# A change to a kernel

A Trainium2 kernel in raw Bass. Each change is traced through the code before it is run; then its result is given, and at the end why.

## The inputs

From the reference program:

~~~python
kernel_name = 'mk_macaron_d1_jaxref_r8_10a83b'
~~~

The reference program's inputs, by name, type and shape:

~~~text
L0_attn_x: float32 [16, 512, 128]
L0_attn_Wq: float32 [128, 128]
L0_attn_bq: float32 [128]
L0_attn_Wk: float32 [128, 128]
L0_attn_bk: float32 [128]
L0_attn_Wv: float32 [128, 128]
L0_attn_bv: float32 [128]
L0_attn_Wo: float32 [128, 128]
L0_attn_bo: float32 [128]
L0_attn_rel_emb: float32 [511, 8]
L0_ffn_ln_gamma: float32 [128]
L0_ffn_ln_beta: float32 [128]
L0_ffn_router_w: float32 [8, 128]
L0_ffn_gate_up_w: float32 [8, 768, 128]
L0_ffn_down_w: float32 [8, 128, 384]
L0_ffn_shared_gate_up_w: float32 [256, 128]
L0_ffn_shared_down_w: float32 [128, 128]
~~~

## The kernel

This version passes the check below. Parts that the changes do not touch are left out, as marked.

~~~python
from contextlib import ExitStack
import numpy as np
import concourse.bass as bass
from concourse import mybir
F32 = mybir.dt.float32
F32R = mybir.dt.float32r
BF16 = mybir.dt.bfloat16
I32 = mybir.dt.int32
U32 = mybir.dt.uint32
ALU = mybir.AluOpType
ACT = mybir.ActivationFunctionType
AX = mybir.AxisListType.X
P = 128
D = 128
B, L = 16, 512
TOK = B * L
NT = TOK // P
JT = L // P
NB = NT // JT
E, FF, SFF = 8, 384, 128
TOPK = 2
FC = FF // P
TR = 2 * P
REG = TOK + TR
ET = (TOPK * TOK) // TR + E
DX = D + 1
NPAD = (TR // P) * E
SPARE = NPAD + (TR // P) * (ET - (TOPK * TOK) // TR)
JP = 2 * JT
H, HD = 16, 8
MAXLEN = 256
LN_EPS = 1e-5
A8 = 8
NQ = L // A8
GT = 16
NG = NQ // GT
RELW = L + NQ - 1
KEYS32 = L // 32
REC = 3 * L
RING = 3
NPAIR = 3
BANKS = 2 * NPAIR
NS = 4
AHEAD = 2
VAT = (5, 13)
XT = 14
class Sems:
    def __init__(self, nc, ctx, prefix):
        self.nc, self.ctx, self.prefix, self.made = nc, ctx, prefix, {}
    def __call__(self, name):
        if name not in self.made:
            self.made[name] = self.ctx.enter_context(self.nc.semaphore(f"{self.prefix}_{name}"))
        return self.made[name]
def wait(eng, *pairs):
    pairs = [(s, v) for s, v in pairs if not (isinstance(v, int) and v <= 0)]
    for _, v in pairs:
        if not isinstance(v, int):
            eng.compute_val(v)
    for s, v in pairs:
        eng.wait_ge(s, v)
class Step:
    def __init__(self, lap, r):
        self.i, self.r = lap, r
    def n(self, off=0):
        return self.i * 4 + (self.r + off)
    def slot(self, off=0, ring=4):
        return (self.r + off) % ring
    def lap(self, off=0):
        return self.i + (self.r + off) // 4
    def pairs(self, off):
        return self.i * 2 + ((self.r + off) // 2 + 1)
    def pair(self, off):
        return (self.r + off) // 2 % 2
    def on(self, off, count):
        return not isinstance(self.i, int) or 0 <= self.n(off) < count
# ... lines 76 to 83 left out
class Chain:
    def __init__(self, eng, sem, base):
        self.eng, self.sem, self.base, self.k = eng, sem, base, 0
    def __call__(self, ins, hold=True):
        ins.then_inc(self.sem, 1)
        self.k += 1
        if hold:
            wait(self.eng, (self.sem, self.base + self.k))
def flat(ap):
    return ap.rearrange("p a b -> p (a b)")
def build(nc, T):
    with ExitStack() as top:
        def sb(ctx, name, shape, dt=F32):
            return ctx.enter_context(nc.sbuf_tensor(name, shape, dt))
        def ps(ctx, name, shape):
            return ctx.enter_context(nc.psum_tensor(name, shape, F32))
        def dram(name, shape):
            return nc.dram_tensor(name, shape, F32).ap()
        XR = sb(top, "residual", [P, NT, D])
# ... lines 103 to 113 left out
        K = dict(nc=nc, T=T, sb=sb, ps=ps, XR=XR, ident=ident, mhalf=mhalf, eps=eps, k1e=k1e, ke2=ke2, gam=gam, bet=bet, xd=xd, yd=yd,
                 rec=rec, otd=otd)
        with nc.semaphore("load_in") as s_in, nc.semaphore("load_c") as s_c, nc.Block() as block:
            @block.sync
            def _(sp):
                xv = T["x"].rearrange("(n p) d -> p n d", p=P)
                for q in range(4):
                    sp.dma_start(XR[:, 16 * q:16 * q + 16, :], xv[:, 16 * q:16 * q + 16, :]).then_inc(s_in, 16)
                sp.wait_ge(s_in, 64)
            @block.scalar
            def _(act):
                act.dma_start(ident[:], T["ident"]).then_inc(s_c, 16)
                act.dma_start(gam[:], T["gamma"]).then_inc(s_c, 16)
                act.dma_start(bet[:], T["beta"]).then_inc(s_c, 16)
                act.wait_ge(s_c, 48)
            @block.vector
            def _(dve):
                for dst, value in ((mhalf, -0.5), (eps, LN_EPS), (k1e, 1.0 + LN_EPS), (ke2, LN_EPS * LN_EPS)):
                    nc.vector.memset(dst[:], value)
        ffn(K, "f1", False)
        attention(K)
        ffn(K, "f2", True)
def ffn(K, tag, last):
    nc, sb = K["nc"], K["sb"]
    with ExitStack() as c:
        R = dict(
            DD=sb(c, tag + "_pdiff", [P, NT]),
# ... lines 141 to 152 left out
def dispatch(K, tag, R, add_attention):
    nc, T, sb, ps, XR, ident, gam, bet, mhalf, k1e, ke2, xd = (
        K[k] for k in ("nc", "T", "sb", "ps", "XR", "ident", "gam", "bet", "mhalf", "k1e", "ke2", "xd"))
    DD, run, Wh, Wl, Wd = (R[k] for k in ("DD", "run", "Wh", "Wl", "Wd"))
    tag = tag + "d"
    WCH = E * 2 * FF // NB
    with ExitStack() as c:
# ... lines 160 to 177 left out
        M = [sb(c, f"{tag}_M{q}", [P, JP, E], BF16) for q in range(2)]
# ... lines 179 to 186 left out
        psR = ps(c, tag + "_psR", [P, L])
# ... lines 188 to 195 left out
        S = Sems(nc, c, tag)
# ... lines 197 to 204 left out
        KA, KC, KD, KE = 8, JT, 18, 8
        NW = 10 + 2 * add_attention
        block = c.enter_context(nc.Block())
        @block.sync
        def _(sp):
            for dst, src in ((rT, "routerT"), (w8, "w8"), (erow, "erow"), (tri, "tri"), (ones, "ones"),
                             (sgT, "shG"), (suT, "shU"), (sdT, "shD")):
                sp.dma_start(dst[:], T[src]).then_inc(s_w, 16)
            sp.dma_start(run[:], T["erow"]).then_inc(s_w, 16)
            sp.dma_start(tid[:], T["tid"]).then_inc(s_w, 16)
            if add_attention:
                sp.dma_start(wo[:], T["WoT"]).then_inc(s_w, 16)
                sp.dma_start(bo[:], T["bo"]).then_inc(s_w, 16)
            sp.dma_start(Wf[:], T["WguT"]).then_inc(s_wf, 16)
            sp.dma_start(Wd[:], T["WdT"]).then_inc(s_wf, 16)
            if add_attention:
                def emit(st_):
                    if st_.on(0, NB):
                        wait(sp, (s_o, st_.n(-3)))
                        sp.dma_start(Os[st_.slot()][:], K["otd"][bass.ds(st_.n(), 1), :, :].rearrange(
                            "a p n -> (a p) n")).then_inc(s_os[st_.slot()], 16)
                run_steps(sp, 0, NB, 4, NB, emit)
            sp.wait_ge(s_wf, 32)
        @block.gpsimd
        def _(pool):
            tt = nc.gpsimd.tensor_tensor
            pool.wait_ge(s_w, 16 * NW)
            def emit(s):
                if s.on(0, NB):
                    wait(pool, (s_A, KA * s.n(1)))
                    tt(ve[:], mv[s.slot()][:, :, 1], k1e[:], ALU.mult).then_inc(s_rs, 1)
                    wait(pool, (s_rs, 3 * s.n() + 1))
                    tt(vf[:], ve[:], ke2[:], ALU.add).then_inc(s_rs, 1)
                    wait(pool, (s_rs, 3 * s.n() + 2), (s_C, KC * s.n(-3)))
                    tt(rs[s.slot()][:], vf[:], mhalf[:], ALU.pow).then_inc(s_rs, 1)
                if s.on(-3, NB):
                    wait(pool, (s_nb, s.n(-2)), (s_id, TOPK * s.n(-2)), (s_E, KE * s.pairs(-3)))
                if s.on(-2, NB):
                    wait(pool, (s_C, KC * s.n(-1)))
                    for k in range(TOPK):
                        nc.gpsimd.tensor_copy(n0[k][s.slot(-2)][:, :, D].bitcast(U32),
                                              tid[:, k, bass.ds(JT * s.n(-2), JT)]).then_inc(s_id, 1)
                if s.on(-3, NB):
                    q = s.slot(-3)
                    for j in range(JT):
                        for k in range(TOPK):
                            at = s.slot(-3, 2) * JT + j
                            pool.indirect_dma_start(
                                xd, bass.IndirectOffsetOnAxis(idx[s.pair(-3)][:, k, at:at + 1], 0),
                                n0[k][q][:, j, :], None).then_inc(s_sc[q], 16)
            run_steps(pool, 0, NB + 3, 4, NB, emit)
            for q in range(4):
                pool.wait_ge(s_sc[q], 16 * TOPK * JT * (NB // 4))
        @block.vector
        def _(dve):
# ... lines 260 to 263 left out
            def bc(col):
                return col.unsqueeze(2).broadcast_to([P, JP, E])
            w8b = w8[:].unsqueeze(1).broadcast_to([P, JP, E])
            def emit(s):
                route = s.r % 2 == 1 and s.on(-3, NB)
                if add_attention and s.on(0, NB):
                    x = XR[:, bass.ds(JT * s.n(), JT), :]
                    wait(dve, (s_o, s.n(1)))
                    tt(x, x, psE[:], ALU.add).then_inc(s_oa, 1)
                    wait(dve, (s_oa, s.n(1)))
# ... lines 274 to 302 left out
                if s.on(-2, NB):
                    wait(dve, (s_sg, s.n(-1)), (s_dn, s.n(-3)))
                    tt(h[s.slot(-2, 2)][:], psU[:], sg[s.slot(-2, 2)][:], ALU.mult).then_inc(s_h, 1)
                if route:
                    m1 = v[:, 3, :]
# ... lines 308 to 311 left out
                    def pick(m, out):
                        ch(nc.vector.reduce_max(m, pr[:], AX))
                        ch(tt(eq[:], pr[:], bc(m), ALU.is_equal))
                        ch(tt(eq[:], eq[:], w8b, ALU.mult))
                        ch(nc.vector.reduce_max(v[:, 5, :], eq[:], AX))
                        ch(tt(out, eq[:], bc(v[:, 5, :]), ALU.is_equal))
# ... lines 318 to 324 left out
                if s.on(-3, NB):
                    x = XR[:, bass.ds(JT * s.n(-3), JT), :]
                    wait(dve, (s_dn, s.n(-2)))
                    nc.vector.scalar_tensor_tensor(out=x, in0=psY[:], scalar=0.5, in1=x,
                                                   op0=ALU.mult, op1=ALU.add).then_inc(s_add, 1)
                if route:
                    ce = Chain(dve, s_E, KE * (s.pairs(-3) - 1))
# ... lines 332 to 342 left out
        def _(act):
            act.wait_ge(s_wf, 32)
            def emit(s):
                if s.r % 2 == 1 and s.on(-3, NB):
                    wait(act, (s_D, KD * (s.pairs(-3) - 1) + 2))
                    nc.scalar.activation(ez[:], z[:], ACT.Exp).then_inc(s_ex, 1)
                if s.on(-1, NB):
                    q = s.slot(-1, 2)
                    wait(act, (s_tp, s.n()), (s_gu, s.n(-2)))
                    nc.scalar.activation(nT[q][:], psT[:], ACT.Identity, bias=bet[:], scale=gam[:]).then_inc(s_nT, 1)
                    q4 = s.slot(-1)
                    wait(act, (s_C, KC * s.n()))
                    nc.scalar.activation(n0[1][q4][:, :, 0:D], n0[0][q4][:, :, 0:D], ACT.Copy).then_inc(s_nb, 1)
                if s.on(-1, NB):
                    wait(act, (s_gu, s.n()), (s_h, s.n(-2)))
                    nc.scalar.activation(sg[q][:], psG[:], ACT.Silu).then_inc(s_sg, 1)
                if s.on(0, NB):
                    w = bass.ds(WCH * s.n(), WCH)
                    nc.scalar.activation(Wh[:, w], Wf[:, w], ACT.Copy).then_inc(s_hi, 1)
            run_steps(act, 0, NB + 2, 4, NB, emit)
        @block.tensor
        def _(pe):
            pe.wait_ge(s_w, 16 * NW)
            pe.wait_ge(s_bf, 2)
            def emit(s):
                if s.on(-1, NB):
                    q4, q = s.slot(-1), s.slot(-1, 2)
                    wait(pe, (s_C, KC * s.n()), (s_nT, s.n(-1)))
                    for j in range(JT):
                        t = nc.tensor.transpose(psT[:, j * P:(j + 1) * P], n0[0][q4][:, j, 0:D], ident[:])
                    t.then_inc(s_tp, 1)
                    wait(pe, (s_nT, s.n()), (s_D, KD * (s.pairs(-1) - 2)))
                    for j in range(JT):
                        at = (q * JT + j) * E
                        t = nc.tensor.matmul(psL[s.pair(-1)][:, at:at + E], nT[q][:, j * P:(j + 1) * P], rT[:],
                                             start=True, stop=True)
                    t.then_inc(s_lg, 1)
                    wait(pe, (s_sg, s.n(-1)), (s_h, s.n(-1)))
                    nc.tensor.matmul(psG[:], sgT[:], nT[q][:], start=True, stop=True)
                    nc.tensor.matmul(psU[:], suT[:], nT[q][:], start=True, stop=True).then_inc(s_gu, 1)
                if s.on(-2, NB):
                    q = s.slot(-2, 2)
                    wait(pe, (s_h, s.n(-1)), (s_add, s.n(-2)))
                    for j in range(JT):
                        t = nc.tensor.matmul(psY[:, j, :], h[q][:, j * P:(j + 1) * P], sdT[:], start=True, stop=True)
                    t.then_inc(s_dn, 1)
                if s.r % 2 == 1 and s.on(-3, NB):
                    m = M[s.pair(-3)]
                    wait(pe, (s_D, KD * s.pairs(-3)), (s_E, KE * (s.pairs(-3) - 1)))
                    nc.tensor.matmul(psR[:, 0:JP * E], trib[:], flat(m[:]), start=True, stop=False,
                                     skip_group_check=True)
                    for j in range(JP):
                        r = nc.tensor.matmul(psR[:, (j + 1) * E:(JP + 1) * E], onesb[:],
                                             m[:, j:j + 1, :].broadcast_to([P, JP - j, E]), start=False,
                                             stop=j == JP - 1, skip_group_check=True)
                    r.then_inc(s_rk, 1)
                if add_attention and s.on(1, NB):
                    oproj(s, 1)
            def oproj(s, off):
                q = s.slot(off)
                wait(pe, (s_os[q], 16 * (s.lap(off) + 1)), (s_oa, s.n(off)))
                nc.tensor.matmul(psE[:], ones[0:1, :], bo[:].unsqueeze(1).broadcast_to([1, JT, D]), start=True,
                                 stop=False, skip_group_check=True)
                for j in range(JT):
                    t = nc.tensor.matmul(psE[:, j, :], Os[q][:, j * P:(j + 1) * P], wo[:], start=False,
                                         stop=j == JT - 1, skip_group_check=True)
                t.then_inc(s_o, 1)
            if add_attention:
                oproj(Step(0, 0), 0)
            run_steps(pe, 0, NB + 2, 8, NB - 4 * add_attention, emit)
def tile_map(K, tag, R):
    nc, T, sb, xd = (K[k] for k in ("nc", "T", "sb", "xd"))
    DD, G1, G2, run, tab = (R[k] for k in ("DD", "G1", "G2", "run", "tab"))
    tag = tag + "m"
    with ExitStack() as c:
        erow = sb(c, tag + "_erow", [P, E])
        part = sb(c, tag + "_part", [P, 1])
# ... lines 420 to 431 left out
        S = Sems(nc, c, tag)
# ... lines 433 to 435 left out
        def _(sp):
            for dst, src in ((erow, "erow"), (part, "part"), (lower, "lower"), (tau, "tau"), (sto, "spareto")):
                sp.dma_start(dst[:], T[src]).then_inc(s_w, 16)
            sp.wait_ge(s_sp, 2)
            sp.dma_start(xd[E * REG:, :].rearrange("(c p) d -> p c d", p=P), spare[:, NPAD:, :]).then_inc(s_x, 16)
            sp.wait_ge(s_x, 16)
        @block.scalar
        def _(act):
            nc.scalar.activation(e2[:], DD[:], ACT.Exp).then_inc(s_a, 1)
        @block.gpsimd
        def _(pool):
            nc.gpsimd.memset(spare[:], 0.0).then_inc(s_sp, 1)
            pool.wait_ge(s_sp, 2)
            pool.wait_ge(s_v, 2 * (TR // P))
            for g in range(TR // P):
                for e in range(E):
                    pool.indirect_dma_start(xd, bass.IndirectOffsetOnAxis(pad[:, g, e:e + 1], 0), spare[:, g * E + e, :],
                                            None                                            ).then_inc(s_p, 16)
            pool.wait_ge(s_p, 16 * E * (TR // P))
        @block.vector
        def _(dve):
            ch = Chain(dve, s_v, 0)
            tt, ts = nc.vector.tensor_tensor, nc.vector.tensor_scalar
            cnt, tf, incl = (a[:, k, :] for k in range(3))
            dve.wait_ge(s_w, 80)
            dve.wait_ge(s_sp, 1)
            nc.vector.tensor_copy(spare[:, :, D].bitcast(U32), sto[:]).then_inc(s_sp, 1)
            for g in range(TR // P):
                ch(ts(a[:, 5, :], run[:], part[:], float(g * P), ALU.add, ALU.add))
                ch(nc.vector.tensor_copy(pad[:, g, :], a[:, 5, :]))
            ch(tt(cnt, run[:], erow[:], ALU.subtract))
            ch(ts(ti[:, 0, :], cnt, float(TR - 1), None, ALU.add))
            ch(ts(ti[:, 1, :], ti[:, 0, :], TR.bit_length() - 1, None, ALU.logical_shift_right))
            ch(nc.vector.tensor_copy(tf, ti[:, 1, :]))
            ch(tt(m[:], lower[:], tf.unsqueeze(1).broadcast_to([P, E, E]), ALU.mult))
            ch(nc.vector.reduce_sum(incl, m[:], AX))
            dve.wait_ge(s_a, 1)
            ch(ts(sh[:], e2[:], 1.0, None, ALU.add))
            ch(nc.vector.reciprocal(G2[:], sh[:]))
            ch(ts(G1[:], G2[:], 0.5, None, ALU.mult))
            ch(tt(G2[:], G1[:], e2[:], ALU.mult))
            ex, nb, ok, t0, t1, t2 = (tv[:, k, :] for k in range(6))
            ch(tt(cm[:], tau[:].unsqueeze(2).broadcast_to([1, ET, E]),
                  incl[0:1, :].unsqueeze(1).broadcast_to([1, ET, E]), ALU.is_ge))
            ch(nc.vector.reduce_sum(ex, cm[:], AX))
            ch(tt(cm[:], cm[:], tf[0:1, :].unsqueeze(1).broadcast_to([1, ET, E]), ALU.mult))
            ch(nc.vector.reduce_sum(nb, cm[:], AX))
            ch(ts(ok, ex, float(E), None, ALU.is_lt))
            ch(tt(t0, ex, ok, ALU.mult))
            ch(nc.vector.tensor_copy(tab[:, 0, :], t0))
            ch(ts(t1, ex, float(REG // TR), None, ALU.mult))
            ch(tt(t2, tau[:], nb, ALU.subtract))
            ch(tt(t1, t1, t2, ALU.add))
            ch(ts(t0, tau[:], float(E * REG // TR - (TOPK * TOK) // TR), None, ALU.add))
            ch(tt(t1, t1, t0, ALU.subtract))
            ch(tt(t1, t1, ok, ALU.mult))
            ch(tt(t2, t1, t0, ALU.add))
            ch(nc.vector.tensor_copy(tab[:, 1, :], t2))
def experts(K, tag, R):
    nc, sb, ps, ident, gam, bet, xd, yd = (K[k] for k in ("nc", "sb", "ps", "ident", "gam", "bet", "xd", "yd"))
    tab, Wh, Wl, Wd = (R[k] for k in ("tab", "Wh", "Wl", "Wd"))
    tag = tag + "x"
    NS = TR // P
    with ExitStack() as c:
# ... lines 500 to 514 left out
        S = Sems(nc, c, tag)
# ... lines 516 to 520 left out
        LOOP = (4, ET - 4)
        def expert(eng, s, off):
            return eng.value_load(tab[0:1, 0, bass.ds(s.n(off), 1)], min_val=0, max_val=E - 1)
        @block.sync
        def _(sp):
            def load(s, off):
                q = s.slot(off)
                row = sp.value_load(tab[0:1, 1, bass.ds(s.n(off), 1)], min_val=0, max_val=(E * REG + (SPARE - NPAD) * P) // TR - 1)
                wait(sp, (s_tx, s.n(off - 3)), (s_to, s.n(off - 3)))
                sp.dma_start(Xs[q][:], xd[bass.ds(row * TR, TR), :].rearrange("(g p) d -> p g d", p=P)
                             ).then_inc(s_ld[q], 16)
            for k in range(2):
                load(Step(0, k), 0)
            def emit(s):
                if s.on(2, ET):
                    load(s, 2)
            run_steps(sp, 0, ET, *LOOP, emit)
        @block.gpsimd
        def _(pool):
            nc.gpsimd.memset(none[:], 0).then_inc(s_no, 1)
            pool.wait_ge(s_no, 1)
            def emit(s):
                if s.on(-2, ET):
                    wait(pool, (s_to, s.n(-1)), (s_y, s.n(-1)))
                if s.on(0, ET):
                    q = s.slot()
                    wait(pool, (s_ld[q], 16 * (s.lap() + 1)), (s_st[q], 16 * NS * s.lap()))
                    col = Xs[q][:, :, D].bitcast(U32)
                    nc.gpsimd.tensor_tensor(to[q][:], col, none[:], ALU.add).then_inc(s_to, 1)
                if s.on(-2, ET):
                    q = s.slot(-2)
                    for g in range(NS):
                        pool.indirect_dma_start(yd, bass.IndirectOffsetOnAxis(to[q][:, g:g + 1], 0), Ys[q][:, g, :],
                                                None).then_inc(s_st[q], 16)
            run_steps(pool, 0, ET + 2, 4, ET, emit)
            for q in range(4):
                pool.wait_ge(s_st[q], 16 * NS * (ET // 4))
        @block.tensor
        def _(pe):
            def tx(s, off):
                q = s.slot(off)
                wait(pe, (s_ld[q], 16 * (s.lap(off) + 1)), (s_xf, s.n(off)))
                for g in range(NS):
                    m = nc.tensor.transpose(psX[:, g, :], Xs[q][:, g, 0:D], ident[:])
                m.then_inc(s_tx, 1)
            tx(Step(0, 0), 0)
            def emit(s):
                if s.on(1, ET):
                    tx(s, 1)
                if s.on(0, ET):
                    q = s.slot(0, 2)
                    wait(pe, (s_hl, 3 * s.n(1)))
                    for k in range(FC):
                        for at, (bank, half) in ((k * P, gate_at[k]), (FF + k * P, up_at[k])):
                            dst = psGU[q][bank][:, half, :]
                            wh, wl = (w[:, at:at + P] for w in (Th[q], Tl[q]))
                            nc.tensor.matmul(dst, wh, Xh[q][:], start=True, stop=False)
                            nc.tensor.matmul(dst, wh, Xl[q][:], start=False, stop=False)
                            m = nc.tensor.matmul(dst, wl, Xh[q][:], start=False, stop=True)
                    m.then_inc(s_gu, 1)
                if s.on(-1, ET):
                    q = s.slot(-1, 2)
                    e = expert(pe, s, -1)
                    wait(pe, (s_h, 2 * s.n()), (s_y, s.n(-1)))
                    for k in range(FC):
                        w = Wd[:, bass.ds(e * FC + k, 1), :].rearrange("p o n -> p (o n)")
                        for g in range(NS):
                            m = nc.tensor.matmul(psY[:, g, :], h[q][:, k, g * P:(g + 1) * P], w,
                                                 start=k == 0 and g == 0, stop=k == FC - 1 and g == NS - 1,
                                                 skip_group_check=True)
                    m.then_inc(s_dn, 1)
            run_steps(pe, 0, ET + 1, *LOOP, emit)
        @block.scalar
        def _(act):
            def xf(s, off):
                wait(act, (s_tx, s.n(off + 1)), (s_hl, 3 * s.n(off - 1)))
                nc.scalar.activation(Xf[s.slot(off, 2)][:], flat(psX[:]), ACT.Identity, bias=bet[:], scale=gam[:]
                                     ).then_inc(s_xf, 1)
            def weights(s, off):
                e = expert(act, s, off)
                nc.scalar.activation(Tl[s.slot(off, 2)][:], Wl[:, bass.ds(e * (2 * FF), 2 * FF)].bitcast(F32),
                                     ACT.Copy).then_inc(s_wl, 1)
            for k in range(2):
                weights(Step(0, k), 0)
            xf(Step(0, 0), 0)
            def emit(s):
                if s.on(1, ET):
                    xf(s, 1)
                if s.on(0, ET):
                    q = s.slot(0, 2)
                    wait(act, (s_gu, s.n(1)), (s_h, 2 * s.n(-1)))
                    nc.scalar.activation(sg[q][:, 0:2, :], psGU[q][0][:], ACT.Silu).then_inc(s_sg, 1)
                    nc.scalar.activation(sg[q][:, 2, :], psGU[q][1][:, 0, :], ACT.Silu).then_inc(s_sg, 1)
                if s.on(2, ET):
                    weights(s, 2)
            run_steps(act, 0, ET, *LOOP, emit)
        @block.vector
        def _(dve):
            def hilo(s, off):
                q = s.slot(off, 2)
                e = expert(dve, s, off)
                wait(dve, (s_xf, s.n(off + 1)), (s_gu, s.n(off - 1)))
                nc.vector.tensor_copy(Xh[q][:], Xf[q][:]).then_inc(s_hl, 1)
                nc.vector.tensor_copy(Th[q][:], Wh[:, bass.ds(e * (2 * FF), 2 * FF)].bitcast(F32)).then_inc(s_hl, 1)
                wait(dve, (s_hl, 3 * s.n(off) + 1))
                nc.vector.tensor_tensor(Xl[q][:], Xf[q][:], Xh[q][:].bitcast(F32), ALU.subtract).then_inc(s_hl, 1)
            hilo(Step(0, 0), 0)
            def emit(s):
                if s.on(-2, ET):
                    q4 = s.slot(-2)
                    wait(dve, (s_dn, s.n(-1)), (s_st[q4], 16 * NS * s.lap(-2)))
                    nc.vector.tensor_copy(Ys[q4][:], psY[:]).then_inc(s_y, 1)
                if s.on(1, ET):
                    hilo(s, 1)
                if s.on(0, ET):
                    q = s.slot(0, 2)
                    wait(dve, (s_sg, 2 * s.n() + 1), (s_dn, s.n(-1)))
                    nc.vector.tensor_tensor(h[q][:, 0:2, :], psGU[q][2][:], sg[q][:, 0:2, :], ALU.mult
                                            ).then_inc(s_h, 1)
                    wait(dve, (s_sg, 2 * s.n(1)))
                    nc.vector.tensor_tensor(h[q][:, 2, :], psGU[q][1][:, 1, :], sg[q][:, 2, :], ALU.mult
                                            ).then_inc(s_h, 1)
            run_steps(dve, 0, ET + 2, 8, ET - 4, emit)
def combine(K, tag, R, last):
    nc, T, sb, ps, XR, ident, mhalf, eps, yd, rec = (
        K[k] for k in ("nc", "T", "sb", "ps", "XR", "ident", "mhalf", "eps", "yd", "rec"))
    G1, G2 = R["G1"], R["G2"]
    tag = tag + "c"
    with ExitStack() as c:
        Y = [sb(c, f"{tag}_Y{q}", [P, TOPK, JT, D]) for q in range(4)]
        S = Sems(nc, c, tag)
# ... lines 652 to 654 left out
        KC, KA = 2 * JT, 2 * JT
# ... lines 656 to 673 left out
        def _(sp):
            if not last:
                for dst, src in ((wq, "WqT"), (wk, "WkT"), (wv, "WvT"), (bq, "bq"), (bk, "bk"), (bv, "bv")):
                    sp.dma_start(dst[:], T[src]).then_inc(s_w, 16)
            yv = yd[0:TOPK * TOK, :].rearrange("(k n p) d -> p k n d", k=TOPK, p=P)
            def load(s, off):
                q = s.slot(off)
                wait(sp, (s_cb, KC * s.n(off - 3)))
                for k in range(TOPK):
                    sp.dma_start(Y[q][:, k, :, :], yv[:, k, bass.ds(JT * s.n(off), JT), :]).then_inc(s_ga[q], 16)
            for k in range(2):
                load(Step(0, k), 0)
            def emit(s):
                if s.on(2, NB):
                    load(s, 2)
                if last and s.on(-1, NB):
                    wait(sp, (s_cb, KC * s.n()))
                    ov = T["out"].rearrange("(n p) d -> p n d", p=P)[:, bass.ds(JT * s.n(-1), JT), :]
                    sp.dma_start(ov, XR[:, bass.ds(JT * s.n(-1), JT), :]).then_inc(s_st[s.slot(-1)], 16)
                if not last and s.on(-3, NB):
                    q, b = s.slot(-3), s.n(-3)
                    wait(sp, (s_f, 3 * s.n(-2)), (s_r, s.n(-2)))
                    sp.dma_start(rec[bass.ds(b, 1), :, :].rearrange("a p n -> (a p) n"), rc[q][:]
                                 ).then_inc(s_st[q], 16)
            run_steps(sp, 0, NB + 3, 4, NB - 4, emit)
            for q in range(4):
                sp.wait_ge(s_st[q], 16 * (NB // 4))
        @block.gpsimd
        def _(pool):
            if last:
                return
            def emit(s):
                if s.on(-1, NB):
                    q = s.slot(-1)
                    wait(pool, (s_A, KA * s.n()))
                    nc.gpsimd.tensor_tensor(ve[:], mv[q][:, :, 1], eps[:], ALU.add).then_inc(s_rs, 1)
                    wait(pool, (s_rs, 2 * s.n(-1) + 1), (s_C, JT * s.n(-3)))
                    nc.gpsimd.tensor_tensor(rs[q][:], ve[:], mhalf[:], ALU.pow).then_inc(s_rs, 1)
            run_steps(pool, 0, NB + 1, 4, NB, emit)
        @block.vector
        def _(dve):
            def emit(s):
                if s.on(-1, NB):
                    q = s.slot(-1)
                    wait(dve, (s_ga[q], 16 * TOPK * (s.lap(-1) + 1)))
                    for k, gate in ((0, G1), (1, G2)):
                        for j in range(JT):
                            t = JT * s.n(-1) + j
                            x = XR[:, bass.ds(t, 1), :].rearrange("p o d -> p (o d)")
                            nc.vector.scalar_tensor_tensor(out=x, in0=Y[q][:, k, j, :], scalar=gate[:, bass.ds(t, 1)],
                                                           in1=x, op0=ALU.mult, op1=ALU.add).then_inc(s_cb, 1)
                        wait(dve, (s_cb, KC * s.n(-1) + JT * (k + 1)))
                if last:
                    return
                if s.on(-1, NB):
                    wait(dve, (s_A, KA * s.n(-1)))
                if s.on(-2, NB):
                    q = s.slot(-2)
                    wait(dve, (s_rs, 2 * s.n(-1)), (s_tp, s.n(-3)))
                    for j in range(JT):
                        nc.vector.tensor_scalar(xn[s.slot(-2, 2)][:, j, :],
                                                flat(XR[:, bass.ds(JT * s.n(-2) + j, 1), :]),
                                                mv[q][:, j, 0:1], rs[q][:, j:j + 1], ALU.subtract, ALU.mult
                                                ).then_inc(s_C, 1)
                if s.on(-1, NB):
                    for j in range(JT):
                        nc.vector.bn_stats(st[:, j, :], flat(XR[:, bass.ds(JT * s.n(-1) + j, 1), :])).then_inc(s_A, 1)
                    wait(dve, (s_A, KA * s.n(-1) + JT))
                if s.on(-3, NB):
                    q, q2 = s.slot(-3), s.slot(-3, 2)
                    wait(dve, (s_f, 3 * s.n(-2)), (s_st[q], 16 * s.lap(-3)))
                    nc.vector.transpose(rc[q][:, 2 * L:3 * L], Vf[q2][:]).then_inc(s_r, 1)
                if s.on(-1, NB):
                    for j in range(JT):
                        nc.vector.bn_aggr(mv[s.slot(-1)][:, j, :], st[:, j, :]).then_inc(s_A, 1)
            run_steps(dve, 0, NB + 3, 8, NB, emit)
# ... lines 750 to 752 left out
        def _(act):
            act.wait_ge(s_w, 96)
            nc.scalar.activation(bks[:], bk[:], ACT.Copy, scale=isq).then_inc(s_bk, 1)
            act.wait_ge(s_bk, 1)
            def emit(s):
                if s.on(-2, NB):
                    q2 = s.slot(-2, 2)
                    wait(act, (s_tp, s.n(-1)), (s_mm, 3 * s.n(-2)))
                    nc.scalar.activation(xT[:], psT[:], ACT.Copy).then_inc(s_xT, 1)
                    q = s.slot(-2)
                    wait(act, (s_r, s.n(-3)), (s_st[q], 16 * s.lap(-2)))
                    r = rc[q]
                    for n, (dst, bias, scale) in enumerate(((r[:, 0:L], bq, 1.0), (r[:, L:2 * L], bks, isq),
                                                            (Vf[q2][:], bv, 1.0))):
                        wait(act, (s_mm, 3 * s.n(-2) + n + 1))
                        nc.scalar.activation(dst, psQ[n][:], ACT.Identity, bias=bias[:], scale=scale
                                             ).then_inc(s_f, 1)
            run_steps(act, 0, NB + 2, 4, NB, emit)
        @block.tensor
        def _(pe):
            pe.wait_ge(s_w, 96)
            def emit(s):
                if s.on(-2, NB):
                    wait(pe, (s_C, JT * s.n(-1)), (s_xT, s.n(-2)))
                    for j in range(JT):
                        m = nc.tensor.transpose(psT[:, j * P:(j + 1) * P], xn[s.slot(-2, 2)][:, j, :], ident[:])
                    m.then_inc(s_tp, 1)
                    wait(pe, (s_xT, s.n(-1)), (s_f, 3 * s.n(-2)))
                    for n, w in enumerate((wq, wk, wv)):
                        nc.tensor.matmul(psQ[n][:], w[:], xT[:], start=True, stop=True).then_inc(s_mm, 1)
            run_steps(pe, 0, NB + 2, 4, NB, emit)
def attention(K):
    nc, T, sb, ps, rec, otd = (K[k] for k in ("nc", "T", "sb", "ps", "rec", "otd"))
    with ExitStack() as c:
        R = sb(c, "rel_windows", [P, RELW])
        mask = sb(c, "mask_block", [P, A8])
        maskp = sb(c, "mask_query", [P, A8])
        sel = sb(c, "sum_select", [P, P])
        KT = [sb(c, f"keys{s}", [P, 2, L]) for s in range(RING)]
        QA = [sb(c, f"queries_by_head{s}", [P, 2, A8, NQ]) for s in range(RING)]
        QB = [sb(c, f"queries_by_row{s}", [P, 2, A8, NQ]) for s in range(RING)]
        VT = [sb(c, f"values{s}", [P, L]) for s in range(RING)]
        SK = [sb(c, f"stat_keys{s}", [P, 2, A8, A8]) for s in range(NS)]
        SR = [sb(c, f"stat_rel{s}", [P, 2, A8, A8]) for s in range(NS)]
        nmx = [sb(c, f"neg_max{s}", [P, 2]) for s in range(NPAIR)]
        Pr = [sb(c, f"probs{s}", [P, 2, L]) for s in range(NPAIR)]
        PT = [sb(c, f"probs_T{s}", [P, KEYS32, GT, 4, A8]) for s in range(2)]
        W = sb(c, "values_diag", [P, 4, KEYS32, 4, HD])
        rs = sb(c, "row_sum", [P, 2, GT])
        rr = sb(c, "row_recip", [P, 2, GT])
        X = sb(c, "recip_spread", [P, GT, A8])
        ri = sb(c, "recip_out", [P, GT, A8])
        OT = [sb(c, f"attn_out{s}", [P, A8, NQ]) for s in range(RING)]
        psS = [ps(c, f"ps_scores{s}", [P, 2, L]) for s in range(NPAIR)]
        psO = ps(c, "ps_out", [P, GT, A8])
        psR = ps(c, "ps_recip", [P, GT, A8])
        S = Sems(nc, c, "att")
        (s_cn, s_ex, s_qk, s_sc, s_mx, s_p, s_tr, s_wz, s_we, s_pv, s_rr, s_x, s_ri, s_o) = (
            S(x) for x in ("consts", "expanded", "qk", "scores", "max", "probs", "transposed", "wzero",
                           "wexp", "pv", "recip", "spread", "recip_out", "out"))
        s_ot = S("out_st")
        s_in = [S(f"qkv_in{s}") for s in range(RING)]
        NIN = 16 * (2 * A8 + 5)
        NCN = 16 * (2 * A8 + 3)
        block = c.enter_context(nc.Block())
        @block.sync
        def _(sp):
            for a in range(A8):
                off = L - 1 - (NQ - 1) - NQ * a
                for p0 in (a * HD, 64 + a * HD):
                    sp.dma_start(R[p0:p0 + HD, :], T["relT"][:, off:off + RELW]).then_inc(s_cn, 16)
            for dst, src in ((mask, "maska"), (maskp, "maskp"), (sel, "sumsel")):
                sp.dma_start(dst[:], T[src]).then_inc(s_cn, 16)
            def load(b):
                q = b % RING
                def halves(at):
                    return rec[b, :, at:at + L].rearrange("(c p) n -> p c n", c=2)
                for p0 in (0, 64):
                    sp.dma_start(KT[q][p0:p0 + 64, :, :], halves(L)).then_inc(s_in[q], 16)
                qa = QA[q][:].rearrange("p c a t -> p c (a t)")
                sp.dma_start(qa[0:64], halves(0)).then_inc(s_in[q], 16)
                sp.dma_start(qa[64:128, :, 0:L - 1], halves(0)[:, :, 1:L]).then_inc(s_in[q], 16)
                for a in range(A8):
                    p0 = a * HD
                    src = rec[b, :, a * NQ:(a + 1) * NQ].rearrange("(h d) t -> d h t", d=HD)
                    qb = QB[q][:].rearrange("p c h t -> p (c h) t")
                    sp.dma_start(qb[64 + p0:64 + p0 + HD], src).then_inc(s_in[q], 16)
                    sp.dma_start(qb[p0:p0 + HD, :, 0:NQ - 1], src[:, :, 1:NQ]).then_inc(s_in[q], 16)
                sp.dma_start(VT[q][:], rec[b, :, 2 * L:3 * L]).then_inc(s_in[q], 16)
            for b in range(RING):
                load(b)
            for b in range(1, B + 1):
                q = (b - 1) % RING
                sp.wait_ge(s_o, b * NG)
                sp.dma_start(otd[b - 1], OT[q][:].rearrange("p a t -> p (a t)")).then_inc(s_ot, 16)
                sp.wait_ge(s_ot, 16 * b)
                if b + 2 < B:
                    sp.wait_ge(s_sc, b * NQ)
                    sp.wait_ge(s_ex, b * NQ)
                    sp.wait_ge(s_we, 4 * b)
                    load(b + 2)
        @block.gpsimd
        def _(pool):
            pool.wait_ge(s_cn, NCN)
            mk = mask[:].unsqueeze(2).broadcast_to([P, A8, A8]).unsqueeze(1).broadcast_to([P, 2, A8, A8])
            mr = mask[:].unsqueeze(1).broadcast_to([P, A8, A8]).unsqueeze(1).broadcast_to([P, 2, A8, A8])
            mq = maskp[:].unsqueeze(1).broadcast_to([P, GT, A8])
            def spread(G):
                pool.wait_ge(s_rr, G + 1)
                wait(pool, (s_pv, G))
                nc.gpsimd.tensor_tensor(X[:], rr[:, G % 2, :].unsqueeze(2).broadcast_to([P, GT, A8]), mq, ALU.mult
                                        ).then_inc(s_x, 1)
            for b in range(B):
                q = b % RING
                pool.wait_ge(s_in[q], NIN * (b // RING + 1))
                for t in range(0, NQ, 2):
                    u = (b * NQ + t) // 2
                    if u >= NS:
                        pool.wait_ge(s_sc, 2 * (u - NS) + 2)
                    qk = QA[q][:, :, :, t].unsqueeze(2).broadcast_to([P, 2, A8, A8])
                    nc.gpsimd.tensor_tensor(SK[u % NS][:], qk, mk, ALU.mult).then_inc(s_ex, 1)
                    qr = QB[q][:, :, :, t].unsqueeze(3).broadcast_to([P, 2, A8, A8])
                    nc.gpsimd.tensor_tensor(SR[u % NS][:], qr, mr, ALU.mult).then_inc(s_ex, 1)
                    G = (b * NQ + t) // GT - 1
                    if t % GT == XT and G >= 0:
                        spread(G)
            spread(B * NG - 1)
        @block.tensor
        def _(pe):
            pe.wait_ge(s_cn, NCN)
            def values(G, part):
                if part == 0:
                    pe.wait_ge(s_tr, (G + 1) * (GT // 2))
                    wait(pe, (s_o, G))
                    pe.wait_ge(s_we, 4 * (G // NG + 1))
                each = KEYS32 // len(VAT)
                for r in range(part * each, (part + 1) * each):
                    for hh in range(4):
                        nc.tensor.matmul(psO[32 * hh:32 * hh + 32, :, :].rearrange("p t a -> p (t a)"),
                                         W[:, hh, r, :, :].rearrange("p k d -> p (k d)"), PT[G % 2][:, r, :, hh, :],
                                         start=(r == 0), stop=(r == KEYS32 - 1))
                if part == len(VAT) - 1:
                    pe.wait_ge(s_x, G + 1)
                    nc.tensor.matmul(psR[:].rearrange("p t a -> p (t a)"), sel[:],
                                     X[:].rearrange("p t a -> p (t a)"), start=True, stop=True).then_inc(s_pv, 1)
            def keys_part(n, h):
                b, q = n // NQ, n // NQ % RING
                if h == 0:
                    if n % NQ == 0:
                        pe.wait_ge(s_in[q], NIN * (b // RING + 1))
                    pe.wait_ge(s_ex, 2 * (n // 2) + 1)
                    wait(pe, (s_p, n - BANKS + 1))
                out = psS[n // 2 % NPAIR][64 * h:64 * h + 64, n % 2, :]
                p = slice(64 * (n % 2), 64 * (n % 2) + 64)
                m = nc.tensor.matmul(out, SK[n // 2 % NS][p, h, :, :].rearrange("p h a -> p (h a)"), KT[q][p, h, :],
                                     start=True, stop=False)
                if h == 1:
                    m.then_inc(s_qk, 1)
            def rel_part(n, h):
                w0 = NQ - 1 - n % NQ
                if h == 0:
                    pe.wait_ge(s_qk, n + 1)
                    pe.wait_ge(s_ex, 2 * (n // 2) + 2)
                out = psS[n // 2 % NPAIR][64 * h:64 * h + 64, n % 2, :]
                p = slice(64 - 64 * (n % 2), 128 - 64 * (n % 2))
                m = nc.tensor.matmul(out, SR[n // 2 % NS][p, h, :, :].rearrange("p h a -> p (h a)"),
                                     R[p, w0:w0 + L], start=False, stop=True)
                if h == 1:
                    m.then_inc(s_sc, 1)
            for n in range(AHEAD):
                for h in range(2):
                    keys_part(n, h)
            for n in range(B * NQ):
                for h in range(2):
                    if n + AHEAD < B * NQ:
                        keys_part(n + AHEAD, h)
                    rel_part(n, h)
                G = n // GT - 1
                if n % GT in VAT and G >= 0:
                    values(G, VAT.index(n % GT))
            for part in range(len(VAT)):
                values(B * NG - 1, part)
        @block.vector
        def _(dve):
            nc.vector.memset(W[:], 0.0).then_inc(s_wz, 1)
            def transpose(U):
                G, pair = U // (GT // 2), U % (GT // 2)
                dve.wait_ge(s_p, 2 * U + 2)
                if pair == 0:
                    wait(dve, (s_pv, G - 1))
                nc.vector.transpose(PT[G % 2][:, :, 2 * pair:2 * pair + 2, :, :].rearrange("p r i h a -> p r (i h a)"),
                                    Pr[U % NPAIR][:].rearrange("p i (r x) -> p r i x", x=32)).then_inc(s_tr, 1)
            def recip(G):
                dve.wait_ge(s_p, GT * (G + 1))
                nc.vector.reciprocal(rr[:, G % 2, :], rs[:, G % 2, :]).then_inc(s_rr, 1)
            def norm(G):
                b, g = G // NG, G % NG
                dve.wait_ge(s_ri, G + 1)
                nc.vector.tensor_tensor(OT[b % RING][:, :, g * GT:(g + 1) * GT].rearrange("p a t -> p t a"), psO[:],
                                        ri[:], ALU.mult).then_inc(s_o, 1)
            for U in range(B * NQ // 2):
                G, pair = U // (GT // 2) - 1, U % (GT // 2)
                dve.wait_ge(s_sc, 2 * U + 2)
                wait(dve, (s_p, 2 * U + 2 - BANKS))
                nc.vector.reduce_max(nmx[U % NPAIR][:], psS[U % NPAIR][:], AX, negate=True).then_inc(s_mx, 1)
                if U >= 1:
                    transpose(U - 1)
                if pair == 0 and G >= 0:
                    recip(G)
                if pair == GT // 2 - 1 and G >= 0:
                    norm(G)
            transpose(B * NQ // 2 - 1)
            recip(B * NG - 1)
            norm(B * NG - 1)
        @block.scalar
        def _(act):
            def spread_out(G):
                wait(act, (s_o, G))
                act.wait_ge(s_pv, G + 1)
                nc.scalar.activation(ri[:], psR[:], ACT.Copy).then_inc(s_ri, 1)
            for n in range(B * NQ):
                b, U, G, tt = n // NQ, n // 2, n // GT, n % GT
                s = U % NPAIR
                if n % 2 == 0:
                    act.wait_ge(s_mx, U + 1)
                    wait(act, (s_tr, U + 1 - NPAIR))
                if tt == 0:
                    wait(act, (s_rr, G - 1))
                nc.scalar.activation(Pr[s][:, n % 2, :], psS[s][:, n % 2, :], ACT.Exp, bias=nmx[s][:, n % 2:n % 2 + 1],
                                     accum_out=rs[:, G % 2, tt:tt + 1]).then_inc(s_p, 1)
                if tt == GT - 2 and G >= 1:
                    spread_out(G - 1)
                k = n % NQ - GT
                if 0 <= k < 4:
                    q = b % RING
                    act.wait_ge(s_wz, 1)
                    wait(act, (s_pv, b * NG))
                    act.wait_ge(s_in[q], NIN * (b // RING + 1))
                    p = slice(32 * k, 32 * k + 32)
                    src = VT[q][p, :].rearrange("p (r hh d) -> p hh r d", hh=4, d=HD)
                    nc.scalar.activation(W[p, :, :, k, :], src, ACT.Copy).then_inc(s_we, 1)
            spread_out(B * NG - 1)
_F = np.float32
def kernel(**inputs):
    import concourse.bacc as _bacc
    from concourse.bass_utils import run_bass_kernel_spmd as _run
    a = {k[3:]: np.asarray(v) for k, v in inputs.items()}
    gu, dn = a["ffn_gate_up_w"], a["ffn_down_w"]
    sgu, sdn = a["ffn_shared_gate_up_w"], a["ffn_shared_down_w"]
    rel = a["attn_rel_emb"]
    rel = np.concatenate([rel[MAXLEN - 1:], rel, np.repeat(rel[-1:], L - 1 - (MAXLEN - 1), axis=0)])
    arrays = {
        "x": a["attn_x"].reshape(TOK, D),
        "ident": np.eye(P, dtype=_F),
        "w8": np.broadcast_to(np.arange(E, 0, -1, dtype=_F), (P, E)),
        "maska": np.concatenate([np.kron(np.eye(A8, dtype=_F), np.ones((HD, 1), _F))] * 2),
        "maskp": np.tile(np.eye(A8, dtype=_F), (H, 1)),
        "sumsel": np.einsum("kK,hH,ad->khaHKd", np.eye(4, dtype=_F), np.eye(4, dtype=_F), np.ones((A8, HD), _F)).reshape(P, P),
        "gamma": a["ffn_ln_gamma"].reshape(D, 1),
        "beta": a["ffn_ln_beta"].reshape(D, 1),
        "routerT": a["ffn_router_w"].T,
        "erow": np.broadcast_to(np.arange(E, dtype=_F) * _F(REG), (P, E)),
        "tri": np.triu(np.ones((P, P), _F), 1),
        "ones": np.ones((P, P), _F),
        "part": np.arange(P, dtype=_F).reshape(P, 1),
        "tid": np.arange(TOPK * TOK, dtype=np.uint32).reshape(TOPK, NT, P).transpose(2, 0, 1),
        "spareto": (TOPK * TOK + np.arange(SPARE * P, dtype=np.uint32)).reshape(SPARE, P).T,
        "lower": np.broadcast_to(np.tril(np.ones((E, E), _F)), (P, E, E)),
        "tau": np.arange(ET, dtype=_F).reshape(1, ET),
        "shG": sgu[:SFF].T, "shU": sgu[SFF:].T, "shD": sdn.T,
        "WguT": gu.reshape(E * 2 * FF, D).T,
        "WdT": dn.transpose(0, 2, 1).reshape(E * FC, P, D).transpose(1, 0, 2),
        "WqT": a["attn_Wq"].T, "WkT": a["attn_Wk"].T, "WvT": a["attn_Wv"].T,
        "bq": a["attn_bq"].reshape(D, 1), "bk": a["attn_bk"].reshape(D, 1), "bv": a["attn_bv"].reshape(D, 1),
        "WoT": a["attn_Wo"].T.reshape(4, 4, HD, D).transpose(1, 0, 2, 3).reshape(D, D),
        "bo": a["attn_bo"].reshape(1, D),
        "relT": rel.T,
    }
    arrays = {f"in_{k}": np.ascontiguousarray(v) for k, v in arrays.items()}
    nc = _bacc.Bacc("TRN2", target_bir_lowering=False, num_devices=1)
    T = {k[3:]: nc.dram_tensor(k, v.shape, U32 if v.dtype == np.uint32 else F32, kind="ExternalInput").ap()
         for k, v in arrays.items()}
    T["out"] = nc.dram_tensor("out", (TOK, D), F32, kind="ExternalOutput").ap()
    build(nc, T)
    r = _run(nc, [arrays], core_ids=[0])
    return r.results[0]["out"].reshape(B, L, D)
~~~

## The check

Each version is built for the chip and then run in the instruction-level simulator with its race detector on. The run must end, and the outputs must be finite and agree with the reference within bounds. A version can fail by a data race, a semaphore race, a deadlock, NaN or inf, wrong values, a read of memory that it has not written, or a refusal by the build. The simulator fills memory that was never written with NaN and refuses most reads of bytes that still belong to an earlier tile. The race detector takes semaphore waits and drains, with what follows from them, as order. Queue order serves between TensorE's matmuls and transposes, except in the row-tile case below; on another engine it does not order a compute instruction's write after an earlier compute instruction's read, whatever the distance. It also counts as data races, when nothing orders them, two engines on one PSUM bank and 32-partition quadrant, reads included; two matmuls from different row tiles of one tiling mode into one bank and quadrant; and two Pool instructions in which different Q7 cores both read or both write the same 16 partitions, the cores being counted from each operand's start partition. A wait on an engine's compute instruction covers its earlier compute instructions. Most reads of SBUF or PSUM bytes last written under another tensor's name are refused, padding included.

## Change 1, to the kernel above

~~~diff
--- before.py
+++ after.py
@@ -42,8 +42,9 @@
 BANKS = 2 * NPAIR
 NS = 4
 AHEAD = 2
-VAT = (5, 13)
+VAT = (5, 9, 13, 17)
 XT = 14
+NORM = (VAT[-1] - GT) // 2 + 2
 class Sems:
     def __init__(self, nc, ctx, prefix):
         self.nc, self.ctx, self.prefix, self.made = nc, ctx, prefix, {}
@@ -797,15 +798,14 @@
         nmx = [sb(c, f"neg_max{s}", [P, 2]) for s in range(NPAIR)]
         Pr = [sb(c, f"probs{s}", [P, 2, L]) for s in range(NPAIR)]
         PT = [sb(c, f"probs_T{s}", [P, KEYS32, GT, 4, A8]) for s in range(2)]
-        W = sb(c, "values_diag", [P, 4, KEYS32, 4, HD])
+        W = [sb(c, f"values_diag{s}", [P, 4, KEYS32, 4, HD]) for s in range(2)]
         rs = sb(c, "row_sum", [P, 2, GT])
         rr = sb(c, "row_recip", [P, 2, GT])
-        X = sb(c, "recip_spread", [P, GT, A8])
+        X = [sb(c, f"recip_spread{s}", [P, GT, A8]) for s in range(2)]
         ri = sb(c, "recip_out", [P, GT, A8])
         OT = [sb(c, f"attn_out{s}", [P, A8, NQ]) for s in range(RING)]
         psS = [ps(c, f"ps_scores{s}", [P, 2, L]) for s in range(NPAIR)]
-        psO = ps(c, "ps_out", [P, GT, A8])
-        psR = ps(c, "ps_recip", [P, GT, A8])
+        psV = [ps(c, f"ps_values{s}", [P, 2, GT, A8]) for s in range(2)]
         S = Sems(nc, c, "att")
         (s_cn, s_ex, s_qk, s_sc, s_mx, s_p, s_tr, s_wz, s_we, s_pv, s_rr, s_x, s_ri, s_o) = (
             S(x) for x in ("consts", "expanded", "qk", "scores", "max", "probs", "transposed", "wzero",
@@ -859,8 +859,8 @@
             mq = maskp[:].unsqueeze(1).broadcast_to([P, GT, A8])
             def spread(G):
                 pool.wait_ge(s_rr, G + 1)
-                wait(pool, (s_pv, G))
-                nc.gpsimd.tensor_tensor(X[:], rr[:, G % 2, :].unsqueeze(2).broadcast_to([P, GT, A8]), mq, ALU.mult
+                wait(pool, (s_pv, G - 1))
+                nc.gpsimd.tensor_tensor(X[G % 2][:], rr[:, G % 2, :].unsqueeze(2).broadcast_to([P, GT, A8]), mq, ALU.mult
                                         ).then_inc(s_x, 1)
             for b in range(B):
                 q = b % RING
@@ -883,18 +883,22 @@
             def values(G, part):
                 if part == 0:
                     pe.wait_ge(s_tr, (G + 1) * (GT // 2))
-                    wait(pe, (s_o, G))
+                    wait(pe, (s_o, G - 1))
                     pe.wait_ge(s_we, 4 * (G // NG + 1))
                 each = KEYS32 // len(VAT)
+                w = W[G // NG % 2]
                 for r in range(part * each, (part + 1) * each):
                     for hh in range(4):
-                        nc.tensor.matmul(psO[32 * hh:32 * hh + 32, :, :].rearrange("p t a -> p (t a)"),
-                                         W[:, hh, r, :, :].rearrange("p k d -> p (k d)"), PT[G % 2][:, r, :, hh, :],
+                        nc.tensor.matmul(psV[G % 2][32 * hh:32 * hh + 32, 0, :, :].rearrange("p t a -> p (t a)"),
+                                         w[:, hh, r, :, :].rearrange("p k d -> p (k d)"), PT[G % 2][:, r, :, hh, :],
                                          start=(r == 0), stop=(r == KEYS32 - 1))
                 if part == len(VAT) - 1:
                     pe.wait_ge(s_x, G + 1)
-                    nc.tensor.matmul(psR[:].rearrange("p t a -> p (t a)"), sel[:],
-                                     X[:].rearrange("p t a -> p (t a)"), start=True, stop=True).then_inc(s_pv, 1)
+                    for hh in range(4):
+                        m = nc.tensor.matmul(psV[G % 2][32 * hh:32 * hh + 32, 1, :, :].rearrange("p t a -> p (t a)"),
+                                             sel[:, 32 * hh:32 * hh + 32],
+                                             X[G % 2][:].rearrange("p t a -> p (t a)"), start=True, stop=True)
+                    m.then_inc(s_pv, 1)
             def keys_part(n, h):
                 b, q = n // NQ, n // NQ % RING
                 if h == 0:
@@ -927,14 +931,17 @@
                     if n + AHEAD < B * NQ:
                         keys_part(n + AHEAD, h)
                     rel_part(n, h)
-                G = n // GT - 1
-                if n % GT in VAT and G >= 0:
-                    values(G, VAT.index(n % GT))
-            for part in range(len(VAT)):
-                values(B * NG - 1, part)
+                for part, at in enumerate(VAT):
+                    if (n - at) % GT == 0 and (n - at) // GT >= 1:
+                        values((n - at) // GT - 1, part)
+            for G in range(B * NG - 2, B * NG):
+                for part, at in enumerate(VAT):
+                    if (G + 1) * GT + at >= B * NQ:
+                        values(G, part)
         @block.vector
         def _(dve):
-            nc.vector.memset(W[:], 0.0).then_inc(s_wz, 1)
+            for w in W:
+                nc.vector.memset(w[:], 0.0).then_inc(s_wz, 1)
             def transpose(U):
                 G, pair = U // (GT // 2), U % (GT // 2)
                 dve.wait_ge(s_p, 2 * U + 2)
@@ -948,7 +955,7 @@
             def norm(G):
                 b, g = G // NG, G % NG
                 dve.wait_ge(s_ri, G + 1)
-                nc.vector.tensor_tensor(OT[b % RING][:, :, g * GT:(g + 1) * GT].rearrange("p a t -> p t a"), psO[:],
+                nc.vector.tensor_tensor(OT[b % RING][:, :, g * GT:(g + 1) * GT].rearrange("p a t -> p t a"), psV[G % 2][:, 0, :, :],
                                         ri[:], ALU.mult).then_inc(s_o, 1)
             for U in range(B * NQ // 2):
                 G, pair = U // (GT // 2) - 1, U % (GT // 2)
@@ -959,17 +966,18 @@
                     transpose(U - 1)
                 if pair == 0 and G >= 0:
                     recip(G)
-                if pair == GT // 2 - 1 and G >= 0:
-                    norm(G)
+                if pair == NORM and G >= 1:
+                    norm(G - 1)
             transpose(B * NQ // 2 - 1)
             recip(B * NG - 1)
+            norm(B * NG - 2)
             norm(B * NG - 1)
         @block.scalar
         def _(act):
             def spread_out(G):
                 wait(act, (s_o, G))
                 act.wait_ge(s_pv, G + 1)
-                nc.scalar.activation(ri[:], psR[:], ACT.Copy).then_inc(s_ri, 1)
+                nc.scalar.activation(ri[:], psV[G % 2][:, 1, :, :], ACT.Copy).then_inc(s_ri, 1)
             for n in range(B * NQ):
                 b, U, G, tt = n // NQ, n // 2, n // GT, n % GT
                 s = U % NPAIR
@@ -980,17 +988,18 @@
                     wait(act, (s_rr, G - 1))
                 nc.scalar.activation(Pr[s][:, n % 2, :], psS[s][:, n % 2, :], ACT.Exp, bias=nmx[s][:, n % 2:n % 2 + 1],
                                      accum_out=rs[:, G % 2, tt:tt + 1]).then_inc(s_p, 1)
-                if tt == GT - 2 and G >= 1:
-                    spread_out(G - 1)
-                k = n % NQ - GT
+                if tt == 2 * NORM - 2 and G >= 2:
+                    spread_out(G - 2)
+                k = n % NQ
                 if 0 <= k < 4:
                     q = b % RING
-                    act.wait_ge(s_wz, 1)
-                    wait(act, (s_pv, b * NG))
+                    act.wait_ge(s_wz, 2)
+                    wait(act, (s_pv, (b - 1) * NG))
                     act.wait_ge(s_in[q], NIN * (b // RING + 1))
                     p = slice(32 * k, 32 * k + 32)
                     src = VT[q][p, :].rearrange("p (r hh d) -> p hh r d", hh=4, d=HD)
-                    nc.scalar.activation(W[p, :, :, k, :], src, ACT.Copy).then_inc(s_we, 1)
+                    nc.scalar.activation(W[b % 2][p, :, :, k, :], src, ACT.Copy).then_inc(s_we, 1)
+            spread_out(B * NG - 2)
             spread_out(B * NG - 1)
 _F = np.float32
 def kernel(**inputs):
~~~

### Trace

1. The diff, in order.
   - Constants: `VAT = (5, 9, 13, 17)` and `NORM = (17 - 16) // 2 + 2 = 2`.
   - Buffers: `W` and `X` become pairs. `psO` and `psR` become `psV[0..1]`, each `[P, 2, GT, A8]`.
   - Pool `spread`: writes `X[G % 2]` after `s_pv >= G - 1`.
   - PE `values`: waits `s_o >= G - 1`, reads `W[G // NG % 2]`, and splits the reciprocal matmul into four column pieces. The call schedule and tail change.
   - DVE: two memsets, and `norm` runs a group later with its own tail.
   - ACT: `spread_out` runs later, and `W[b % 2]` is filled at `k = 0..3` with waits on `s_wz` 2 and `s_pv >= (b-1)*NG`.

2. Space. One `W` is 4*16*4*8*4 = 8 KiB, so growth is 8.5 KiB. The printed attention buffers plus the 32 KiB `XR` come to about 181 KiB: PT 64, KT/QA/QB 36, W 16, Pr 12, VT 6, OT 6, the rest small. The usable space is about 208 KiB. The top-level lines left out look small (vectors and `ident`), so the margin is wide.

3. PSUM banks. `psS` takes 3 x 4 KiB = 6 banks. Each `psV` is 2*16*8*4 = 1 KiB. Could both share bank 6, so that PE writes `psV[1]` while DVE reads `psV[0]`? The allocator is not printed. In `experts`, `psX` and `psY` hold 1 KiB of data each beside six `psGU` banks. PE's `tx(s, 1)` there may run while DVE copies `psY`, with no wait between them, and the checked kernel runs clean. That fits one bank per tensor. The declarations are left out, so this is evidence rather than proof. With separate banks the total is 8.

4. Call schedule of `values`, with B*NQ = 1024. At n=1, at=17 gives (n-at)//16 = -1; at n=17 it gives 0; neither calls. n=21, 25, 29, 33 call `values(0, 0..3)`, and n=37 starts `values(1, 0)`. Each part covers 16/4 = 4 values of `r`. Last trips: n=1013, 1017, 1021 call `values(62, 0..2)`. In the tail, G=62 gives 1008+at >= 1024 only for at=17, and G=63 runs all four. Every part runs once, in group order.

5. Accumulation bits. The `r == 0` matmuls start on four separate quadrants, M=32 each, K=128. Does the later `start=True` into half 1 of the same bank damage half 0? It comes after `r == 15` has been issued for all `hh`. The Trainium skill's page "PSUM — Partial Sum Buffer" says that `first_mm` clears bits, not data, over the bank and the quadrants written. The half 0 sums are complete by then and keep their values. `sel[:, 32hh:32hh+32]` gives the same 32 output rows as before, and all 128 partitions are written. The single increment sits on the last matmul; the Trainium skill's "TensorE: Matmul & The Clock Gate" says matmuls complete in program order.

6. Reuse of `psV`. `values(G,0)` waits `s_o >= G-1`, so `norm(G-2)` has finished, and that norm waited for `s_ri >= G-1`, so ACT has read half 1 of the same buffer. `values(2,0)` at n=53 needs `s_o >= 1`, which is `norm(0)`. ACT reads after `s_pv >= G+1`, and DVE reads the same bank only after `s_ri >= G+1`. The three engines take turns on each bank. `ri` is single: `spread_out(G)` waits `s_o >= G`, so `norm(G-1)` has read it.

7. Does the later norm close a cycle? For a middle G, `norm(G-2)` sits at DVE U=8G+2. `spread_out(G-2)` sits on ACT after exp n=16G+2, and `values(G-2,3)` sits on PE at n=16G+1.
   - The PE part needs `s_x >= G-1`, from Pool at t=14 of group G-1. That needs `recip(G-2)` at U=8(G-1) and `s_pv >= G-3`, both earlier.
   - ACT needs that `s_pv` and `s_o >= G-2`, from U=8(G-1)+2.
   - DVE at U=8G+1 runs `transpose(8G)`, which needs `s_pv >= G-1`. Its `s_sc >= 16G+4` already puts PE past n=16G+1.
   - At U=8G+2 DVE needs `s_sc >= 16G+6`. PE reaches `rel_part(16G+5)` before `values(G-1,0)`, and that part wants `s_o >= G-2` and `s_tr >= 8G`, both earlier.

   No edge points back.

8. Tail. DVE's loop ends with `norm(61)` at U=506, then `transpose(511)`, `recip(63)`, `norm(62)`, `norm(63)`. ACT's loop ends with `spread_out(61)` at n=1010, then 62 and 63. PE's `values(62,3)` needs `s_x >= 63` from Pool at t=62 of the last batch. `values(63,0)` needs `s_o >= 62`, given by `norm(61)`. Pool's `spread(63)` needs `s_rr >= 64` and `s_pv >= 62`. ACT's 62 needs `s_pv >= 63`, and 63 needs `s_o >= 63`, from `norm(62)`. `s_o` ends at 64, as sync's last `s_o >= b * NG` wants.

9. `W`. ACT fills `W[b % 2]` at n=64b+k after `s_pv >= 4(b-1)`, so all groups up to batch b-2, the last readers of that buffer, are done. For b=0 and b=1 the bound is <= 0 and is skipped, since nothing has read yet. For b=2 it is 4. `s_wz >= 2` covers both memsets, so the off-diagonal zeros exist under both names. PE waits `s_we >= 4(b+1)` at n=64b+21, while ACT writes the fourth slice at n=64b+3. Batch b-1's final parts at 64b+1 to 64b+17 read the other buffer. `VT[q]` is covered by the `s_in[q]` wait, and its reload by `s_we >= 4b`.

10. `X`, `rr`, `PT`, `rs`. `spread(G)` overwrites `X[G%2]` after `s_pv >= G-1`, so `values(G-2)` has read it. `recip(G)` has no direct wait on Pool's read of `rr[:, G%2]` by `spread(G-2)`. Can it overtake? DVE's earlier `transpose(8G)` waited `s_pv >= G-1`, whose matmul waited `s_x >= G-1`; the chain closes. That same wait protects `PT[G%2]` against `values(G-2)`. `rs` is rewritten by ACT only after `s_rr >= G-1`.

11. `OT` and the sync loads. Batch b-1's last norm now falls near n=64b+20. `load(b+2)` follows it and is needed only at n=64(b+2)-2, so the ring of 3 does not starve. Norms of batch b rest on `s_in` of batch b, whose load followed `s_ot >= 16(b-2)`; the DMA of batch b-3 has therefore left `OT[b%3]`.

12. Weighing. No race, cycle or wrong slot was found. The riskiest new access is PE's write of `psV[G % 2]` beside DVE and ACT reads. It is closed by `wait(pe, (s_o, G - 1))` for the same buffer, and by separate banks for the other. The remaining doubt is the unprinted allocator of step 3. The forecast is a pass.

Verdict before the run: it passes the check (chance of passing: 90 in 100).

### Result

The version passed the check. It also gave the right result on a Trainium2 chip.

## Why change 1 passed

A near version failed with a data race:

~~~text
PsumBankConflict: PSUM bank conflict (core 0): DVE READ(ps_out) and the earlier PE WRITE(ps_out) both use PSUM bank 6, partitions 0-31, and nothing orders them: the earlier instruction is PE instruction #2517 and engine DVE is only synchronized with PE instructions through #2504.
Prior Instruction I-8050 :  PE Matmult out=[dt.float32@ps_out_set+128:[[256, 32], [1, 128]]] in=[dt.float32@probs_T1_set+1536:[[8192, 128], [32, 16], [1, 8]], dt.float32@values_diag0_set+96:[[2048, 128], [1, 32]]] start_tensor_calc=False stop_tensor_calc=False tile_size=(128, 32) tile_position=(0, 0) 
[cut]
~~~

From that version to this one (the hunks that bear on the fault; 2 others are left out):

~~~diff
--- before.py
+++ after.py
@@ -806,6 +806,5 @@
         OT = [sb(c, f"attn_out{s}", [P, A8, NQ]) for s in range(RING)]
         psS = [ps(c, f"ps_scores{s}", [P, 2, L]) for s in range(NPAIR)]
-        psO = ps(c, "ps_out", [P, 2, GT, A8])
-        psR = ps(c, "ps_recip", [P, 2, GT, A8])
+        psV = [ps(c, f"ps_values{s}", [P, 2, GT, A8]) for s in range(2)]
         S = Sems(nc, c, "att")
         (s_cn, s_ex, s_qk, s_sc, s_mx, s_p, s_tr, s_wz, s_we, s_pv, s_rr, s_x, s_ri, s_o) = (
@@ -891,5 +890,5 @@
                 for r in range(part * each, (part + 1) * each):
                     for hh in range(4):
-                        nc.tensor.matmul(psO[32 * hh:32 * hh + 32, G % 2, :, :].rearrange("p t a -> p (t a)"),
+                        nc.tensor.matmul(psV[G % 2][32 * hh:32 * hh + 32, 0, :, :].rearrange("p t a -> p (t a)"),
                                          w[:, hh, r, :, :].rearrange("p k d -> p (k d)"), PT[G % 2][:, r, :, hh, :],
                                          start=(r == 0), stop=(r == KEYS32 - 1))
@@ -957,5 +956,5 @@
                 b, g = G // NG, G % NG
                 dve.wait_ge(s_ri, G + 1)
-                nc.vector.tensor_tensor(OT[b % RING][:, :, g * GT:(g + 1) * GT].rearrange("p a t -> p t a"), psO[:, G % 2, :, :],
+                nc.vector.tensor_tensor(OT[b % RING][:, :, g * GT:(g + 1) * GT].rearrange("p a t -> p t a"), psV[G % 2][:, 0, :, :],
                                         ri[:], ALU.mult).then_inc(s_o, 1)
             for U in range(B * NQ // 2):
~~~

The easiest place to break is PE starting group G while DVE has not yet normalised group G-1. Change 1 relaxed PE's guard to `wait(pe, (s_o, G - 1))`, which covers only `norm(G-2)`. So group G must be in a different bank from group G-1, and `psV[G % 2]` provides that. The same guard protects reuse of the buffer, while `s_pv` and then `s_ri` order ACT's read and DVE's read within it.

The near version used the same relaxed guard but put both groups' value sums in one tensor, `psO[..., G % 2, ...]`. Its message names bank 6, partitions 0-31. The PE write at `ps_out_set+128` is the odd half, fed by `probs_T1_set`, with r = 3 and hh = 0. DVE was synchronised only through PE #2504, and the write is #2517. The message does not print the DVE instruction; it is likely `norm(G-1)` reading the even half. Different columns do not help: the PSUM page of the Trainium skill says that two engines on one bank and quadrant collide whatever the address, and the message applies the same rule. In the kernel before change 1, `wait(pe, (s_o, G))` prevented this overlap.

The trace in hindsight. The forecast was right. Step 6 decided it: `s_o >= G-1` frees the same buffer, and the neighbouring group has the other one. Step 7 shows that the later norm closes no cycle. Step 3 rested on left-out `experts` declarations and an unprinted allocator. The clean run is consistent with separate banks for `psV[0]` and `psV[1]`, since step 6's schedule leaves neighbouring groups unordered; the bank numbers themselves are not printed. The trace did not say that halves of one tensor would fail, which the near run shows.

To carry over. When a PSUM accumulator is double-buffered and its producer's wait is relaxed by one group, check that the two copies lie in different banks or different 32-partition quadrants, not merely different columns, and that the relaxed wait still covers the last reader of the same copy.
